# A change to a kernel

A Trainium2 kernel in raw Bass. Each change is traced through the code before it is run; then its result is given, and at the end why.

## The inputs

From the reference program:

~~~python
kernel_name = 'mk_gnn_ffn_d1_gnn_r32_30d5a1'
~~~

The reference program's inputs, by name, type and shape:

~~~text
x: float32 [3125, 256]
src: int32 [53125]
dst: int32 [53125]
edge_weight: float32 [53125]
L0_gnn_W1: float32 [256, 256]
L0_gnn_b1: float32 [256]
L0_gnn_W2: float32 [256, 256]
L0_gnn_b2: float32 [256]
L0_ffn_attention_mask: float32 [8, 1, 1, 128]
L0_ffn_wr: float32 [256, 1]
L0_ffn_br: float32 [1]
L0_ffn_w1: float32 [256, 1024]
L0_ffn_b1: float32 [1024]
L0_ffn_w2: float32 [1024, 256]
L0_ffn_b2: float32 [256]
~~~

## The kernel

This version passes the check below. Parts that the changes do not touch are left out, as marked.

~~~python
import concourse.bass as bass
from concourse import mybir
from contextlib import ExitStack
P = 128
N = 3125
D = 256
E = 53125
H = 1024
NB = -(-N // P)
NP = NB * P
KEEP = max(1, int(0.5 * N)) - 1
QT = -(-KEEP // P)
NCH = 5
TC = 84
assert NCH * TC * P >= E and TC % 12 == 0 and TC % 2 == 0
STEPS = TC + NB - 1
assert STEPS % 12 == 0 and STEPS <= P and TC < P
RING = TC // 2
U = 12
HG = U // 2
NS = 6
NG = TC // U
SG = STEPS // U
BG = 3
assert SG == 3 * BG and NG == 2 * BG + 1
EPS = 1e-5
BIG = 3.0e38
XP = 5
XB = NB // XP
LG = -(-NB // 4)
def build(nc, x, src, dst, w_edge, W1, b1, W2, b2, wr, br, fw1, fb1, fw2, fb2, out):
    f32 = mybir.dt.float32
    i32 = mybir.dt.int32
    bf16 = mybir.dt.bfloat16
    ALU = mybir.AluOpType
    ACT = mybir.ActivationFunctionType
    AX = mybir.AxisListType
    DVE = [mybir.EngineType.DVE]
    PE = [mybir.EngineType.PE]
    ctx = ExitStack()
    with ctx:
        def sb(name, shape, dt=f32):
            return ctx.enter_context(nc.sbuf_tensor(name, shape, dt))
        def sem(name):
            return ctx.enter_context(nc.semaphore(name))
        ego_rows = nc.dram_tensor("ego_rows", [NP, D], f32, kind="Internal").ap()
        xn2_rows = nc.dram_tensor("xn2_rows", [NP, D], f32, kind="Internal").ap()
        base_rows = nc.dram_tensor("base_rows", [NP, D], f32, kind="Internal").ap()
        X = sb("X", [P, NB, D])
        EGO = sb("EGO", [P, NB, D])
        SIDE = sb("SIDE", [P, NB + 1, D])
        ROWS = sb("ROWS", [P, RING * D])
        EDGE_SRC = sb("EDGE_SRC", [P, NCH * TC], i32)
        EDGE_DST = sb("EDGE_DST", [P, NCH * TC], i32)
        EDGE_W = sb("EDGE_W", [P, NCH * TC])
        OH = sb("OH", [P, NB * TC], bf16)
        CNT = sb("CNT", [P, NB * TC])
        IOTA = sb("IOTA", [P, (NB + 1) * P])
        IDENT = sb("IDENT", [P, P])
        LOWER = sb("LOWER", [P, P])
        BELOW = sb("BELOW", [P, P])
        ONES = sb("ONES", [P, P])
        ONESB = sb("ONESB", [P, P], bf16)
        ZEROB = sb("ZEROB", [P, NB], bf16)
        PIDX = sb("PIDX", [P, 1])
        W1S = sb("W1S", [P, 2, D])
        W2S = sb("W2S", [P, 2, D])
        BROW = sb("BROW", [3, 3, D])
        BREST = sb("BREST", [3, 3, D])
        BHI = sb("BHI", [3, 3, D], bf16)
        BPART = sb("BPART", [3, 3, D], bf16)
        FW1 = sb("FW1", [P, 2, H])
        FB1 = sb("FB1", [P, H // P])
        WRB = sb("WRB", [P, D])
        BRB = sb("BRB", [P, 1])
        BLK = sb("BLK", [P, TC], i32)
        POSF = sb("POSF", [P, TC])
        POSI = sb("POSI", [P, TC], i32)
        QR = sb("QR", [P, 2, TC], i32)
        QRF = sb("QRF", [P, 2, TC])
        KEYF = sb("KEYF", [P, TC])
        CX = sb("CX", [P, NB + 1])
        NCNT = sb("NCNT", [P, NB])
        BASE = sb("BASE", [P, NB])
        SM_I = sb("SM_I", [P, 4, NB + 1], i32)
        SM_F = sb("SM_F", [P, 8, NB + 1])
        STEPV = sb("STEPV", [P, 8])
        TAB = sb("TAB", [1, 2, STEPS], i32)
        TABP = sb("TABP", [1, 2, STEPS], i32)
        OHQ = sb("OHQ", [P, 2, HG, TC], bf16)
        PSEL = sb("PSEL", [P, U, P])
        PVAL = sb("PVAL", [P, U, 2 * TC])
        SKEY = sb("SKEY", [P, TC], i32)
        SHI = sb("SHI", [P, TC], i32)
        SDST = sb("SDST", [P, 2, TC], i32)
        SSRC = sb("SSRC", [P, 2, TC])
        SW = sb("SW", [P, 2, TC])
        SEL = sb("SEL", [P, 4, P])
        STAT = sb("STAT", [P, NB, 6])
        MV = sb("MV", [P, NB, 2])
        RS = sb("RS", [P, 4, NB])
        WT = sb("WT", [P, NB])
        perm_ps = ctx.enter_context(nc.psum_tensor("perm_ps", [P, 512], f32))
        step_ps = [ctx.enter_context(nc.psum_tensor(f"step_ps{i}", [P, 512], f32)) for i in range(2)]
        small_ps = ctx.enter_context(nc.psum_tensor("small_ps", [P, 512], f32))
        wide_ps = [ctx.enter_context(nc.psum_tensor(f"wide_ps{i}", [P, 512], f32)) for i in range(4)]
        def step_out(k):
            return (*step_ps, *wide_ps[0:2])[k % 4][:, 0:D]
# ... lines 109 to 125 left out
        s_dve = sem("s_dve")
        s_hist = sem("s_hist")
        s_base = sem("s_base")
        s_stepv = sem("s_stepv")
        s_tabmm = sem("s_tabmm")
        s_tab = sem("s_tab")
        s_posq = sem("s_posq")
        s_ohq = sem("s_ohq")
        s_pval = sem("s_pval")
        s_abs = sem("s_abs")
        s_perm = sem("s_perm")
# ... lines 137 to 177 left out
        XFLAT = X[:, :, :].rearrange("p b d -> p (b d)")
        WROW = XFLAT[:, 0:NP]
        BEATS = ROWS[:, 0:NP].bitcast(bf16).rearrange("p (k n) -> p k n", k=2)
        KSEL = ROWS[:, NP:2 * NP].rearrange("p (b m) -> p b m", b=NB)
        KVAL = ROWS[:, 2 * NP:2 * NP + NB * 2 * QT].rearrange("p (b k q) -> p b k q", b=NB, k=2)
        KOH = ROWS[:, 2 * NP + NB * 2 * QT:2 * NP + NB * 3 * QT].rearrange("p (b q) -> p b q", b=NB)
        TOK = ROWS[:, 0:8 * D]
        TOKT = ROWS[:, 8 * D:16 * D]
        HT = ROWS[:, 16 * D:32 * D].rearrange("p (k n) -> p k n", k=H // P)
        TBASE = ROWS[:, 32 * D:40 * D]
        YOUT = XFLAT[:, 0:8 * D]
        MIX = ROWS[:, 0:8 * D].rearrange("p (k m d) -> p k m d", k=4, m=2)
        MIXT = ROWS[:, 8 * D:12 * D].rearrange("p (k a n) -> p k a n", k=2, a=4)
        RELU = ROWS[:, 24 * D:32 * D].rearrange("p (k d) -> p k d", k=4)
        SCR = ROWS[:, 16 * D:(16 + XB) * D]
        NODE = sb("NODE", [P, NB])
        LATER = sb("LATER", [P, NB])
        BEATEN = sb("BEATEN", [P, 2, NB])
        SLOT = sb("SLOT", [P, QT])
        KEPT = sb("KEPT", [P, QT], i32)
        KEPTO = sb("KEPTO", [P, QT], i32)
        KEPTW = sb("KEPTW", [P, QT])
        KF = sb("KF", [P, 3, NB])
        KI = sb("KI", [P, 3, NB], i32)
        KQR = sb("KQR", [P, 2, NB])
        GROUPS = [list(range(q, min(q + 4, QT))) for q in range(0, QT, 4)]
        block = ctx.enter_context(nc.Block())
        @block.sync
        def _(sp):
# ... lines 207 to 213 left out
            sp.dma_start(W2S[:, :, :], W2.rearrange("(k p) n -> p k n", p=P)).then_inc(s_wts, 16)
            sp.dma_start(BROW[:, 0, :], bass.AP(tensor=b1.tensor, offset=0, ap=[[0, 3], [1, D]])).then_inc(s_wts, 16)
            sp.dma_start(BROW[:, 1, :], bass.AP(tensor=b2.tensor, offset=0, ap=[[0, 3], [1, D]])).then_inc(s_wts, 16)
            sp.dma_start(BROW[:, 2, :], bass.AP(tensor=fb2.tensor, offset=0, ap=[[0, 3], [1, D]])).then_inc(s_wts, 16)
            sp.dma_start(FW1[:, :, :], fw1.rearrange("(k p) n -> p k n", p=P)).then_inc(s_wts, 16)
            sp.dma_start(FB1[:, :], fb1).then_inc(s_wts, 16)
            sp.dma_start(WRB[:, :], bass.AP(tensor=wr.tensor, offset=0, ap=[[0, P], [1, D]])).then_inc(s_wts, 16)
            sp.dma_start(BRB[:, :], bass.AP(tensor=br.tensor, offset=0, ap=[[0, P], [1, 1]])).then_inc(s_wts, 16)
            ev = ego_rows.rearrange("(b p) d -> p b d", p=P)
            for i in range(XP):
# ... lines 224 to 241 left out
        def mix(pool, b, k):
            ego = EGO[:, bass.ds(b, 1), :].rearrange("p a d -> p (a d)")
            side = SIDE[:, bass.ds(b, 1), :].rearrange("p a d -> p (a d)")
            pool.tensor_tensor(MIX[:, k, 0, :], ego, side, ALU.add)
            pool.tensor_tensor(MIX[:, k, 1, :], ego, side, ALU.mult).then_inc(s_mix, 1)
        def base_sum(pool, at, n, i):
            pool.wait_ge(s_xn2, i + 1)
            pool.tensor_tensor(BASE2[:, bass.ds(at, n), :], X[:, bass.ds(at, n), :],
                               XN2[:, bass.ds(at, n), :], ALU.add).then_inc(s_sum2, 1)
# ... lines 251 to 309 left out
            def mix_group(i):
                for k in range(4):
                    pool.wait_ge(s_mixT_mm, i * 4 + k - 3)
                    mix(pool, i * 4 + k, k)
# ... lines 314 to 322 left out
            def store_kept(q):
                pool.wait_ge(s_y, q + 1)
                pool.indirect_dma_start(
                    out=out, out_offset=bass.IndirectOffsetOnAxis(ap=KEPTO[:, q:q + 1], axis=0),
                    in_=YOUT[:, (q % 8) * D:(q % 8 + 1) * D], in_offset=None,
                    bounds_check=NP - 1, oob_is_err=False).then_inc(s_out, 16)
# ... lines 329 to 354 left out
        def _(act):
            def permute_half(c, g, h, first=False, values=True):
# ... lines 357 to 359 left out
                for k in range(h * HG, (h + 1) * HG):
                    last = act.activation(PSEL[:, k, :], IOTA[:, 0:P], ACT.Abs, bias=QRF[:, 1, bass.ds(g * U + k, 1)])
                last.then_inc(s_abs, 1)
                if values:
                    act.wait_ge(s_ohq, n + 1)
# ... lines 365 to 371 left out
                act.activation(PSEL[:, h * HG:(h + 1) * HG, :], PSEL[:, h * HG:(h + 1) * HG, :], ACT.Relu,
                               scale=-1.0, bias=1.0).then_inc(s_perm, 1)
            act.wait_ge(s_posq, 1)
            for g in range(NG):
                for h in range(2):
# ... lines 377 to 381 left out
            with act.Fori(1, NCH) as c:
                act.wait_ge(s_posq, c + 1)
                with act.Fori(0, NG) as g:
                    for h in range(2):
                        permute_half(c, g, h)
            def copy_mix(b, k, first=False):
                act.wait_ge(s_mixT_mm, b + 1)
                if not first:
                    act.wait_ge(s_gnn, b - 1)
                act.activation(MIXT[:, k % 2, :, :].rearrange("p a n -> p (a n)"), step_ps[k % 2][:, :],
                               ACT.Copy).then_inc(s_mixT, 1)
            def relus(b, k, first=False):
                act.wait_ge(s_gnn, b + 1)
                if not first:
                    act.wait_ge(s_x2, b - 3)
                act.activation(RELU[:, k % 4, :], wide_ps[k % 4][:, :], ACT.Copy, scale=0.01).then_inc(s_relu, 1)
            def root(n, i):
                act.wait_ge(s_var2, i + 1)
                act.activation(RS[:, 1, 0:n], RS[:, 0, 0:n], ACT.Sqrt).then_inc(s_std2, 1)
# ... lines 401 to 438 left out
        def _(dve):
            chain = {"base": 0, "n": 0}
            def link(ins):
                chain["n"] += 1
                ins.then_inc(s_dve, 1)
                dve.wait_ge(s_dve, chain["base"] + chain["n"])
            def rsqrt_newton(v, s, y, t):
                link(nc.vector.reciprocal(y, s))
                link(nc.vector.tensor_tensor(t, y, y, ALU.mult))
                link(nc.vector.tensor_tensor(t, t, v, ALU.mult))
                link(nc.vector.tensor_scalar(t, t, -0.5, 1.5, ALU.mult, ALU.add))
                link(nc.vector.tensor_tensor(y, y, t, ALU.mult))
            oh = OH[:, :].rearrange("p (b t) -> p b t", b=NB)
            cnt = CNT[:, :].rearrange("p (b t) -> p b t", b=NB)
            def sort(c, par):
                start = chain["n"]
                e_src = EDGE_SRC[:, bass.ds(c * TC, TC)]
                e_dst = EDGE_DST[:, bass.ds(c * TC, TC)]
                nc.vector.scalar_tensor_tensor(KEYF[:, :], e_src, 4096.0, e_dst, ALU.mult, ALU.add)
                link(nc.vector.tensor_scalar(BLK[:, :], e_src, 7, None, ALU.logical_shift_right))
                link(nc.vector.tensor_tensor(oh, BLK[:, :].unsqueeze(1).to_broadcast([P, NB, TC]),
                                             IOTA[:, 0:NB].unsqueeze(2).to_broadcast([P, NB, TC]), ALU.is_equal))
                link(nc.vector.tensor_tensor_scan(CNT[:, :], OH[:, :], OH[:, :], 0.0, ALU.add, ALU.max))
                link(nc.vector.tensor_copy(CX[:, 1:NB + 1], cnt[:, :, TC - 1]))
                nc.vector.tensor_tensor(NCNT[:, :], CX[:, 1:NB + 1], CX[:, 0:NB], ALU.subtract).then_inc(s_hist, 1)
                dve.wait_ge(s_base, c + 1)
                link(nc.vector.scalar_tensor_tensor(BASE[:, :], small_ps[:, 0:NB], -1.0, CX[:, 0:NB],
                                                    ALU.add, ALU.subtract))
                nc.vector.tensor_copy(SM_F[:, 0, :], small_ps[:, 32:32 + NB + 1])
                link(nc.vector.tensor_copy(SM_I[:, 0, :], small_ps[:, 32:32 + NB + 1]))
                link(nc.vector.tensor_tensor(cnt, cnt, BASE[:, :].unsqueeze(2).to_broadcast([P, NB, TC]), ALU.add))
                link(nc.vector.tensor_tensor(CNT[:, :], CNT[:, :], OH[:, :], ALU.mult))
                link(nc.vector.tensor_reduce(POSF[:, :], cnt.rearrange("p b t -> p t b"), AX.X, ALU.add))
                link(nc.vector.tensor_copy(POSI[:, :], POSF[:, :]))
                nc.vector.tensor_scalar(QR[:, 0, :], POSI[:, :], 7, None, ALU.logical_shift_right)
                link(nc.vector.tensor_scalar(QR[:, 1, :], POSI[:, :], P - 1, None, ALU.bitwise_and))
                nc.vector.tensor_copy(QRF[:, 0, :], QR[:, 0, :])
                nc.vector.tensor_scalar(QRF[:, 1, :], QR[:, 1, :], -1.0, None, ALU.mult).then_inc(s_posq, 1)
                nc.vector.tensor_scalar(SM_I[:, 1, :], SM_I[:, 0, :], 7, None, ALU.logical_shift_right)
                link(nc.vector.tensor_scalar(SM_I[:, 2, :], SM_I[:, 0, :], P - 1, None, ALU.add))
                link(nc.vector.tensor_scalar(SM_I[:, 3, :], SM_I[:, 2, :], 7, None, ALU.logical_shift_right))
                nc.vector.tensor_tensor(SM_F[:, 1, 0:NB], SM_I[:, 3, 1:NB + 1], SM_I[:, 1, 0:NB], ALU.subtract)
                link(nc.vector.tensor_tensor(SM_F[:, 2, 0:NB], SM_F[:, 0, 1:NB + 1], SM_F[:, 0, 0:NB], ALU.is_gt))
                link(nc.vector.tensor_tensor(SM_F[:, 3, 0:NB], SM_F[:, 1, 0:NB], SM_F[:, 2, 0:NB], ALU.mult))
                link(nc.vector.tensor_tensor_scan(SM_F[:, 4, 0:NB], SM_F[:, 3, 0:NB], SM_F[:, 3, 0:NB], 0.0,
                                                  ALU.add, ALU.max))
                link(nc.vector.tensor_tensor(SM_F[:, 5, 0:NB], SM_I[:, 1, 0:NB], SM_F[:, 4, 0:NB], ALU.subtract))
                nc.vector.tensor_tensor(SM_F[:, 6, 0:NB], SM_F[:, 5, 0:NB], SM_F[:, 3, 0:NB], ALU.add)
                link(nc.vector.tensor_scalar(SM_F[:, 7, 0:NB], SM_F[:, 4, 0:NB], PIDX[:, 0:1], 0.0, ALU.is_le, ALU.add,
                                             accum_out=STEPV[:, 3:4]))
                link(nc.vector.scalar_tensor_tensor(SM_F[:, 5, 0:NB], IOTA[:, 0:NB], STEPV[:, 3:4], SM_F[:, 6, 0:NB],
                                                    ALU.is_equal, ALU.mult, accum_out=STEPV[:, 4:5]))
                link(nc.vector.tensor_scalar(STEPV[:, 5:6], STEPV[:, 4:5], PIDX[:, 0:1], None, ALU.add))
                link(nc.vector.tensor_scalar(STEPV[:, 0:1], STEPV[:, 5:6], float(TC - 1), None, ALU.min))
                link(nc.vector.tensor_scalar(STEPV[:, 6:7], STEPV[:, 0:1], float(RING), -float(RING), ALU.is_ge, ALU.mult))
                nc.vector.scalar_tensor_tensor(STEPV[:, 1:2], STEPV[:, 3:4], float(P), STEPV[:, 0:1], ALU.mult, ALU.add)
                link(nc.vector.tensor_tensor(STEPV[:, 7:8], STEPV[:, 6:7], STEPV[:, 0:1], ALU.add))
                nc.vector.tensor_scalar(STEPV[:, 2:3], STEPV[:, 7:8], float(D), None, ALU.mult).then_inc(s_stepv, 1)
                dve.wait_ge(s_tabmm, c + 1)
                tab = small_ps[0:1, 64:64 + 2 * STEPS].rearrange("p (k m) -> p k m", k=2)
                nc.vector.tensor_copy(TAB[:, par, :], tab[:, 0, :])
                nc.vector.tensor_copy(TABP[:, par, :], tab[:, 1, :]).then_inc(s_tab, 1)
                return chain["n"] - start
            def destination_tiles(c, g, h):
                dve.wait_ge(s_perm, (c * NG + g) * 2 + h - 1)
                if h:
                    dve.wait_ge(s_pval, (c + 1) * NG + g)
                nc.vector.tensor_tensor(OHQ[:, h, :, :], IOTA[:, 0:TC].unsqueeze(1).to_broadcast([P, HG, TC]),
                                        QRF[:, 0, bass.ds(g * U + h * HG, HG)].unsqueeze(2).to_broadcast([P, HG, TC]),
                                        ALU.is_equal).then_inc(s_ohq, 1)
            def key_values(c, g):
                n = (c * NG + g) * 2 + 1
                dve.wait_ge(s_ohq, n + 1)
                dve.wait_ge(s_perm_used, (n - 1) * HG + 1)
                nc.vector.tensor_tensor(PVAL[:, HG:U, 0:TC], OHQ[:, 1, :, :],
                                        KEYF[:, bass.ds(g * U + HG, HG)].unsqueeze(2).to_broadcast([P, HG, TC]),
                                        ALU.mult).then_inc(s_pval, 1)
            def wrap_up(c, par):
                start = chain["n"]
                dve.wait_ge(s_perm_used, (c + 1) * TC + 1)
                nc.vector.tensor_copy(SW[:, par, :], perm_ps[:, TC:2 * TC])
                link(nc.vector.tensor_copy(SKEY[:, :], perm_ps[:, 0:TC]))
                nc.vector.tensor_scalar(SDST[:, par, :], SKEY[:, :], 4095, None, ALU.bitwise_and)
                link(nc.vector.tensor_scalar(SHI[:, :], SKEY[:, :], 12, None, ALU.logical_shift_right))
                nc.vector.tensor_copy(SSRC[:, par, :], SHI[:, :]).then_inc(s_sorted, 1)
                return chain["n"] - start
            dve.wait_ge(s_edges, 48)
            dve.wait_ge(s_const, 8)
            nc.vector.memset(ONESB[:, :], 1.0)
            nc.vector.memset(ZEROB[:, :], 0.0)
            link(nc.vector.memset(CX[:, 0:1], 0.0))
            n_sort = sort(0, 0)
            def statistics(i):
                part = slice(i * XB, (i + 1) * XB)
                dve.wait_ge(s_xin[i], 16)
                for b in range(i * XB, (i + 1) * XB):
                    last = nc.vector.bn_stats(STAT[:, b, :], X[:, b, :])
                link(last)
                for b in range(i * XB, (i + 1) * XB):
                    last = nc.vector.bn_aggr(MV[:, b, :], STAT[:, b, :])
                link(last)
                nc.vector.tensor_scalar(RS[:, 0, part], MV[:, part, 1], EPS, None, ALU.add).then_inc(s_var, 1)
            def normalise(i):
                part = slice(i * XB, (i + 1) * XB)
                dve.wait_ge(s_std, i + 1)
                rsqrt_newton(RS[:, 0, part], RS[:, 1, part], RS[:, 2, part], RS[:, 3, part])
                for b in range(i * XB, (i + 1) * XB):
                    last = nc.vector.tensor_scalar(EGO[:, b, :], X[:, b, :], MV[:, b, 0:1], RS[:, 2, b:b + 1],
                                                   ALU.subtract, ALU.mult)
                last.then_inc(s_ego, 1)
            def first_tiles(h):
                if h >= 2:
                    dve.wait_ge(s_pval, h - 1)
                nc.vector.tensor_tensor(OHQ[:, h % 2, :, :], IOTA[:, 0:TC].unsqueeze(1).to_broadcast([P, HG, TC]),
                                        QRF[:, 0, h * HG:(h + 1) * HG].unsqueeze(2).to_broadcast([P, HG, TC]),
                                        ALU.is_equal).then_inc(s_ohq, 1)
            def first_values(h):
                dve.wait_ge(s_ohq, h + 1)
                if h >= 2:
                    dve.wait_ge(s_perm_used, (h - 1) * HG + 1)
                slots = slice(h % 2 * HG, (h % 2 + 1) * HG)
                nc.vector.tensor_tensor(PVAL[:, slots, 0:TC], OHQ[:, h % 2, :, :],
                                        KEYF[:, h * HG:(h + 1) * HG].unsqueeze(2).to_broadcast([P, HG, TC]), ALU.mult)
                nc.vector.tensor_tensor(PVAL[:, slots, TC:2 * TC], OHQ[:, h % 2, :, :],
                                        EDGE_W[:, h * HG:(h + 1) * HG].unsqueeze(2).to_broadcast([P, HG, TC]),
                                        ALU.mult).then_inc(s_pval, 1)
            dve.wait_ge(s_posq, 1)
            first_tiles(0)
            for g in range(NG):
# ... lines 568 to 576 left out
            before = chain["n"]
            per_chunk = n_sort + n_wrap
            dve.wait_ge(s_late_const, 2)
            def load_steps(par, m):
                v = nc.values_load_multi_w_load_instructions(
                    TAB[0:1, par, bass.ds(m, 4)], engines=DVE, min_val=0, max_val=NB * P + P - 1,
                    skip_runtime_bounds_check_because="from the step table")[1]
                return [((x & (P - 1)).with_bounds(min_val=0, max_val=TC - 1), (x >> 7).with_bounds(min_val=0, max_val=NB)) for x in v]
            def step_sel(m, s, tile, blk, par):
                if s >= 4:
                    dve.wait_ge(s_step, m + s - 3)
                nc.vector.tensor_scalar(SEL[:, s % 4, :], IOTA[:, bass.ds(blk * P, P)],
                                        SSRC[:, par, bass.ds(tile, 1)], SW[:, par, bass.ds(tile, 1)],
                                        ALU.is_equal, ALU.mult).then_inc(s_sel, 1)
            def step_add(m, s, blk):
                dve.wait_ge(s_step, m + s + 1)
                if s:
                    dve.wait_ge(s_added, m + s)
                part = SIDE[:, bass.ds(blk, 1), :].rearrange("p a d -> p (a d)")
                nc.vector.tensor_tensor(part, part, step_out(s), ALU.add).then_inc(s_added, 1)
            def body(c, par, g, tiles_of=None, permuted=0, ends=False, wrap=None):
                m = c * STEPS + g * U
                v = [load_steps(par, g * U)]
                for s in range(BG * U):
                    n, k = divmod(s, U)
                    step_sel(m, s, *v[s // 4][s % 4], par)
                    if s >= 2:
                        step_add(m, s - 2, v[(s - 2) // 4][(s - 2) % 4][1])
                    if s % 4 == 1 and s + 4 < BG * U:
                        v.append(load_steps(par, g * U + s + 3))
                    if s % HG == 1 and s < U * permuted:
                        if s < U * permuted - 2 * HG or not ends:
                            destination_tiles(tiles_of, g + n + 1, (s // HG) % 2)
                        if (s // HG) % 2 == 0:
                            key_values(tiles_of, g + n)
                    if wrap is not None and s == U:
                        wrap_up(*wrap)
                for s in (BG * U - 2, BG * U - 1):
                    step_add(m, s, v[-1][s % 4][1])
                dve.wait_ge(s_added, m + BG * U)
            def chunk(c, par, more):
                dve.wait_ge(s_tab, c + 1)
                dve.wait_ge(s_sorted, c + 1)
                if more:
                    chain["base"], chain["n"] = before + c * per_chunk, 0
                    sort(c + 1, 1 - par)
                    destination_tiles(c + 1, 0, 0)
                    destination_tiles(c + 1, 0, 1)
                    with dve.Fori(0, 2) as i:
                        body(c, par, i * BG, tiles_of=c + 1, permuted=BG)
                    body(c, par, 2 * BG, tiles_of=c + 1, permuted=1, ends=True, wrap=(c + 1, 1 - par))
                else:
                    with dve.Fori(0, 3) as i:
                        body(c, par, i * BG)
            with dve.Fori(0, (NCH - 1) // 2) as i:
                chunk(i * 2, 0, True)
                chunk(i * 2 + 1, 1, True)
            chunk(NCH - 1, 0, False)
            chain["base"], chain["n"] = before + (NCH - 1) * per_chunk, 0
            def residual(b, k, between=None):
                xb = X[:, bass.ds(b, 1), :].rearrange("p a d -> p (a d)")
                dve.wait_ge(s_relu, b + 1)
                nc.vector.tensor_tensor(RELU[:, k, :], RELU[:, k, :], wide_ps[k][:, :], ALU.max).then_inc(s_leak, 1)
                if between:
                    between(0)
# ... lines 642 to 652 left out
            def aggregate(n, i):
                dve.wait_ge(s_stat, i * 4 + n)
                dve.sem_inc(s_dve_seen, 1)
                for k in range(n):
                    last = nc.vector.bn_aggr(MV[:, k, :], STAT[:, k, :])
                link(last)
            def variances(n):
                nc.vector.tensor_scalar(RS[:, 0, 0:n], MV[:, 0:n, 1], EPS, None, ALU.add).then_inc(s_var2, 1)
            def newton(n, i, steps):
                v, r, y, t = (RS[:, k, 0:n] for k in range(4))
                for step in steps:
# ... lines 664 to 672 left out
                    else:
                        link(nc.vector.tensor_tensor(y, y, t, ALU.mult))
            def normalise2(at, k):
                b = bass.ds(at + k, 1)
                return nc.vector.tensor_scalar(XN2[:, b, :], X[:, b, :], MV[:, k, 0:1], RS[:, 2, k:k + 1],
                                               ALU.subtract, ALU.mult)
            def weight(at, k):
                b = bass.ds(at + k, 1)
                return nc.vector.scalar_tensor_tensor(SCR[:, k * D:(k + 1) * D],
                                                      XN2[:, b, :].rearrange("p a d -> p (a d)"),
                                                      1.0, WRB[:, :], ALU.mult, ALU.mult, accum_out=WT[:, b])
            def group_part(at, i, k, j):
                if (k, j) == (0, 0):
                    aggregate(4, i)
# ... lines 687 to 699 left out
                elif (k, j) == (2, 2):
                    normalise2(at, 2)
                    normalise2(at, 3).then_inc(s_xn2, 1)
                elif (k, j) == (3, 0):
                    dve.wait_ge(s_xn2, i + 1)
# ... lines 705 to 708 left out
                elif (k, j) == (3, 2):
                    weight(at, 3).then_inc(s_wt, 1)
                    dve.wait_ge(s_wt, i + 1)
            gbase, per_group = chain["base"], 1 + 5
# ... lines 713 to 730 left out
            nc.vector.scalar_tensor_tensor(SCR[:, 0:D], XN2[:, NB - 1, :], 1.0, WRB[:, :],
                                           ALU.mult, ALU.mult, accum_out=WT[:, NB - 1:NB]).then_inc(s_wt, 1)
            dve.wait_ge(s_wt, LG)
            link(nc.vector.tensor_scalar(WT[:, :], WT[:, :], BRB[:, 0:1], None, ALU.add))
# ... lines 735 to 741 left out
            for b in range(NB):
# ... lines 743 to 750 left out
                nc.vector.scalar_tensor_tensor(cmp[:, own], WROW[:, own], w, LOWER[:, :], ALU.is_le, ALU.mult,
                                               accum_out=BEATEN[:, 0, b:b + 1]).then_inc(s_beats, 1)
            dve.wait_ge(s_beats, NB)
            link(nc.vector.tensor_tensor(LATER[:, :], LATER[:, :], BEATEN[:, 0, :], ALU.subtract))
# ... lines 755 to 771 left out
            for i in range(XP):
                part = slice(i * XB, (i + 1) * XB)
                nc.vector.tensor_tensor(KSEL[:, part, :], IOTA[:, 0:P].unsqueeze(1).to_broadcast([P, XB, P]),
                                        KQR[:, 1, part].unsqueeze(2).to_broadcast([P, XB, P]),
                                        ALU.is_equal).then_inc(s_pack, 1)
            dve.wait_ge(s_pack_used, XP)
            nc.vector.tensor_copy(KEPT[:, :], perm_ps[:, 0:QT])
# ... lines 779 to 792 left out
        def _(pe):
            pe.wait_ge(s_const, 8)
            def sort(c):
                pe.wait_ge(s_hist, c + 1)
                nc.tensor.matmul(small_ps[:, 0:NB], LOWER[:, :], NCNT[:, :], start=True, stop=False)
                nc.tensor.matmul(small_ps[:, 0:NB], ONES[:, :], CX[:, 0:NB], start=False, stop=True)
                nc.tensor.matmul(small_ps[:, 32:32 + NB + 1], ONES[:, :], CX[:, :], start=True, stop=True).then_inc(s_base, 1)
                pe.wait_ge(s_stepv, c + 1)
                for k in range(2):
                    last = nc.tensor.matmul(small_ps[0:1, 64 + k * STEPS:64 + (k + 1) * STEPS], STEPV[:, k + 1:k + 2],
                                            IDENT[:, 0:STEPS], start=True, stop=True)
                last.then_inc(s_tabmm, 1)
            def permute_tile(c, g, k, start, stop, first_chunk=False):
                if k % HG == 0:
                    pe.wait_ge(s_perm, (c * NG + g) * 2 + k // HG + 1)
                    if first_chunk:
                        pe.wait_ge(s_pval, g * 2 + k // HG + 1)
                    elif k // HG == 1:
                        pe.wait_ge(s_pval, (c + 1) * NG + g + 1)
                nc.tensor.matmul(perm_ps[:, 0:2 * TC], PSEL[:, k, :], PVAL[:, k, :],
                                 start=start, stop=stop).then_inc(s_perm_used, 1)
            def load_tiles(par, g):
                return nc.values_load_multi_w_load_instructions(
                    TABP[0:1, par, bass.ds(g * U, U)], engines=PE, min_val=0, max_val=(RING - 1) * D,
                    skip_runtime_bounds_check_because="from the step table")[1]
            def body(c, par, g, gathered=BG, permuted=0, cn=None, start=False, stop=False):
                m = c * STEPS + g * U
                pe.sem_inc(s_pe_seen, 1)
                v = [load_tiles(par, g)]
                for s in range(BG * U):
                    n, k = divmod(s, U)
                    if n < permuted:
                        permute_tile(cn, g + n, k, start and s == 0, stop and s == U * permuted - 1)
                    if k == 4 and n + 1 < BG:
                        pe.sem_inc(s_pe_seen, 1)
                        v.append(load_tiles(par, g + n + 1))
                    if n < gathered:
                        pe.wait_ge(s_gather[k % NS], (c * (TC // NS) + (g + n) * (U // NS) + k // NS + 1) * 16)
                    pe.wait_ge(s_sel, m + s + 1)
                    if s >= 4:
                        pe.wait_ge(s_added, m + s - 3)
                    nc.tensor.matmul(step_out(s), SEL[:, s % 4, :], ROWS[:, bass.ds(v[n][k], D)],
                                     start=True, stop=True).then_inc(s_step, 1)
            def permutes(c, g, start, stop):
                for k in range(U):
                    permute_tile(c, g, k, start and k == 0, stop and k == U - 1, first_chunk=True)
            pe.sem_inc(s_perm_used, 1)
            sort(0)
            permutes(0, 0, True, False)
            with pe.Fori(1, NG - 1) as g:
                permutes(0, g, False, False)
            permutes(0, NG - 1, False, True)
            def chunk(c, par, more):
                pe.wait_ge(s_tab, c + 1)
                if more:
                    sort(c + 1)
                    pe.wait_ge(s_sorted, c + 1)
                    body(c, par, 0, permuted=BG, cn=c + 1, start=True)
                    body(c, par, BG, permuted=BG, cn=c + 1)
                    body(c, par, 2 * BG, gathered=1, permuted=1, cn=c + 1, stop=True)
                else:
                    with pe.Fori(0, 2) as i:
                        body(c, par, i * BG)
                    body(c, par, 2 * BG, gathered=1)
# ... lines 857 to 861 left out
            pe.wait_ge(s_bias, 7)
            def transposes(b, k, first=False):
                pe.wait_ge(s_mix, b + 1)
                if not first:
                    pe.wait_ge(s_mixT, b - 1)
                for m in range(2):
                    for h in range(2):
                        last = nc.tensor.transpose(step_ps[k % 2][:, (2 * m + h) * P:(2 * m + h + 1) * P],
                                                   MIX[:, k % 4, m, h * P:(h + 1) * P], IDENT[:, :])
                last.then_inc(s_mixT_mm, 1)
            def layers(b, k, first=False):
                pe.wait_ge(s_mixT, b + 1)
                if not first:
                    pe.wait_ge(s_leak, b - 3)
                for m, wm in enumerate((W1S, W2S)):
                    o = wide_ps[k % 4][:, m * D:(m + 1) * D]
                    for h in range(2):
                        nc.tensor.matmul(o, MIXT[:, k % 2, 2 * m + h, :], wm[:, h, :], start=(h == 0), stop=False)
                    last = nc.tensor.matmul(o, ONESB[0:3, :], BPART[0:3, m, :], start=False, stop=True)
                last.then_inc(s_gnn, 1)
            pe.wait_ge(s_added, NCH * STEPS)
            transposes(0, 0, True)
            for b in range(4):
# ... lines 885 to 893 left out
            for i in range(-(-NB // 4)):
                if i >= 4:
                    pe.wait_ge(s_wrow, i - 3)
                for n in range(min(4, NB - 4 * i)):
                    b = 4 * i + n
                    last = nc.tensor.transpose(wide_ps[i % 4][:, n * P:(n + 1) * P],
                                               WT[:, b:b + 1].to_broadcast([P, P]), IDENT[:, :])
                last.then_inc(s_wrow_mm, 1)
            pe.wait_ge(s_wrow, -(-NB // 4))
            nc.tensor.matmul(small_ps[:, 0:NB], ONESB[:, :], ZEROB[:, :], start=True, stop=False)
            for b in range(NB):
                pe.wait_ge(s_beats, b + 1)
                for i in range(b, NB):
                    last = nc.tensor.matmul(small_ps[:, i:i + 1], BEATS[:, b % 2, i * P:(i + 1) * P], ONESB[:, 0:1],
                                            start=False, stop=(b == NB - 1))
                last.then_inc(s_beats_used, 1)
            pe.wait_ge(s_rank, 1)
            nc.tensor.matmul(small_ps[:, 0:1], LOWER[:, :], KF[:, 2, NB - 1:NB], start=True, stop=True).then_inc(s_rank_mm, 1)
            for i in range(XP):
                pe.wait_ge(s_pack, i + 1)
                for b in range(i * XB, (i + 1) * XB):
                    last = nc.tensor.matmul(perm_ps[:, 0:2 * QT], KSEL[:, b, :], KVAL[:, b, :, :],
                                            start=(b == 0), stop=(b == NB - 1))
                last.then_inc(s_pack_used, 1)
            pairs = [(g, j) for g, tiles in enumerate(GROUPS) for j in range(0, len(tiles), 2)]
            def token_transposes(g):
                for pair, (gg, j) in enumerate(pairs):
                    if gg != g:
                        continue
                    if pair >= 2:
                        pe.wait_ge(s_tokT, pair - 1)
                    for n, q in enumerate(GROUPS[g][j:j + 2]):
                        pe.wait_ge(s_tokens[q % 4], 16 * (q // 4 + 1))
                        for h in range(2):
                            last = nc.tensor.transpose(step_ps[pair % 2][:, h * 256 + n * P:h * 256 + (n + 1) * P],
                                                       TOK[:, (q % 8) * D + h * P:(q % 8) * D + (h + 1) * P], IDENT[:, :])
                    last.then_inc(s_tokT_mm, 1)
            token_transposes(0)
            pe.wait_ge(s_fw2, 16)
            for g, tiles in enumerate(GROUPS):
# ... lines 934 to 936 left out
                for k in range(H // P):
                    at = g * (H // P) + k
                    if at >= 2:
                        pe.wait_ge(s_h, at - 1)
                    for h in range(2):
                        last = nc.tensor.matmul(wide_ps[k % 2][:, 0:n], FW1[:, h, k * P:(k + 1) * P], tokt[:, h, 0:n],
                                                start=(h == 0), stop=(h == 1))
                    last.then_inc(s_h_mm, 1)
                if g + 1 < len(GROUPS):
                    token_transposes(g + 1)
# ... lines 947 to 954 left out
_INS = ["x", "src", "dst", "edge_weight", "L0_gnn_W1", "L0_gnn_b1", "L0_gnn_W2", "L0_gnn_b2",
        "L0_ffn_wr", "L0_ffn_br", "L0_ffn_w1", "L0_ffn_b1", "L0_ffn_w2", "L0_ffn_b2"]
def kernel(**inputs):
# ... lines 958 to 964 left out
    def edges(v, fill):
        w = np.full((NCH * TC * P,), fill, v.dtype)
        w[:E] = v
        return w.reshape(P, NCH * TC)
# ... lines 969 to 979 left out
    ap = {k: nc.dram_tensor(f"in_{k}", v.shape, _mybir.dt.from_np(v.dtype), kind="ExternalInput").ap()
          for k, v in arrays.items()}
    out = nc.dram_tensor("out_rows", (NP, D), _mybir.dt.float32, kind="ExternalOutput").ap()
# ... lines 983 to 988 left out
~~~

## The check

Each version is built for the chip and then run in the instruction-level simulator with its race detector on. The run must end, and the outputs must be finite and agree with the reference within bounds. A version can fail by a data race, a semaphore race, a deadlock, NaN or inf, wrong values, a read of memory that it has not written, or a refusal by the build. The simulator fills memory that was never written with NaN and refuses most reads of bytes that still belong to an earlier tile.

## Change 1, to the kernel above

~~~diff
--- before.py
+++ after.py
@@ -14,11 +14,13 @@
 TC = 84
 assert NCH * TC * P >= E and TC % 12 == 0 and TC % 2 == 0
 STEPS = TC + NB - 1
-assert STEPS % 12 == 0 and STEPS <= P and TC < P
+assert STEPS % 12 == 0 and STEPS <= P and TC < P and (NB + 1) * P <= 4096
 RING = TC // 2
 U = 12
 HG = U // 2
 NS = 6
+CODE = 4096
+TABLE_STEPS = 13
 NG = TC // U
 SG = STEPS // U
 BG = 3
@@ -85,7 +87,8 @@
         SM_I = sb("SM_I", [P, 4, NB + 1], i32)
         SM_F = sb("SM_F", [P, 8, NB + 1])
         STEPV = sb("STEPV", [P, 8])
-        TAB = sb("TAB", [1, 2, STEPS], i32)
+        TAB = sb("TAB", [1, 2, SG // BG, -(-BG * U // 8) * 4], i32)
+        PACK = sb("PACK", [P, STEPS // 2])
         TABP = sb("TABP", [1, 2, STEPS], i32)
         OHQ = sb("OHQ", [P, 2, HG, TC], bf16)
         PSEL = sb("PSEL", [P, U, P])
@@ -126,7 +129,7 @@
         s_dve = sem("s_dve")
         s_hist = sem("s_hist")
         s_base = sem("s_base")
-        s_stepv = sem("s_stepv")
+        s_table = sem("s_table")
         s_tabmm = sem("s_tabmm")
         s_tab = sem("s_tab")
         s_posq = sem("s_posq")
@@ -450,7 +453,7 @@
                 link(nc.vector.tensor_tensor(y, y, t, ALU.mult))
             oh = OH[:, :].rearrange("p (b t) -> p b t", b=NB)
             cnt = CNT[:, :].rearrange("p (b t) -> p b t", b=NB)
-            def sort(c, par):
+            def sort(c):
                 start = chain["n"]
                 e_src = EDGE_SRC[:, bass.ds(c * TC, TC)]
                 e_dst = EDGE_DST[:, bass.ds(c * TC, TC)]
@@ -474,31 +477,52 @@
                 link(nc.vector.tensor_scalar(QR[:, 1, :], POSI[:, :], P - 1, None, ALU.bitwise_and))
                 nc.vector.tensor_copy(QRF[:, 0, :], QR[:, 0, :])
                 nc.vector.tensor_scalar(QRF[:, 1, :], QR[:, 1, :], -1.0, None, ALU.mult).then_inc(s_posq, 1)
-                nc.vector.tensor_scalar(SM_I[:, 1, :], SM_I[:, 0, :], 7, None, ALU.logical_shift_right)
-                link(nc.vector.tensor_scalar(SM_I[:, 2, :], SM_I[:, 0, :], P - 1, None, ALU.add))
-                link(nc.vector.tensor_scalar(SM_I[:, 3, :], SM_I[:, 2, :], 7, None, ALU.logical_shift_right))
-                nc.vector.tensor_tensor(SM_F[:, 1, 0:NB], SM_I[:, 3, 1:NB + 1], SM_I[:, 1, 0:NB], ALU.subtract)
-                link(nc.vector.tensor_tensor(SM_F[:, 2, 0:NB], SM_F[:, 0, 1:NB + 1], SM_F[:, 0, 0:NB], ALU.is_gt))
-                link(nc.vector.tensor_tensor(SM_F[:, 3, 0:NB], SM_F[:, 1, 0:NB], SM_F[:, 2, 0:NB], ALU.mult))
-                link(nc.vector.tensor_tensor_scan(SM_F[:, 4, 0:NB], SM_F[:, 3, 0:NB], SM_F[:, 3, 0:NB], 0.0,
-                                                  ALU.add, ALU.max))
-                link(nc.vector.tensor_tensor(SM_F[:, 5, 0:NB], SM_I[:, 1, 0:NB], SM_F[:, 4, 0:NB], ALU.subtract))
-                nc.vector.tensor_tensor(SM_F[:, 6, 0:NB], SM_F[:, 5, 0:NB], SM_F[:, 3, 0:NB], ALU.add)
-                link(nc.vector.tensor_scalar(SM_F[:, 7, 0:NB], SM_F[:, 4, 0:NB], PIDX[:, 0:1], 0.0, ALU.is_le, ALU.add,
-                                             accum_out=STEPV[:, 3:4]))
-                link(nc.vector.scalar_tensor_tensor(SM_F[:, 5, 0:NB], IOTA[:, 0:NB], STEPV[:, 3:4], SM_F[:, 6, 0:NB],
-                                                    ALU.is_equal, ALU.mult, accum_out=STEPV[:, 4:5]))
-                link(nc.vector.tensor_scalar(STEPV[:, 5:6], STEPV[:, 4:5], PIDX[:, 0:1], None, ALU.add))
-                link(nc.vector.tensor_scalar(STEPV[:, 0:1], STEPV[:, 5:6], float(TC - 1), None, ALU.min))
-                link(nc.vector.tensor_scalar(STEPV[:, 6:7], STEPV[:, 0:1], float(RING), -float(RING), ALU.is_ge, ALU.mult))
-                nc.vector.scalar_tensor_tensor(STEPV[:, 1:2], STEPV[:, 3:4], float(P), STEPV[:, 0:1], ALU.mult, ALU.add)
-                link(nc.vector.tensor_tensor(STEPV[:, 7:8], STEPV[:, 6:7], STEPV[:, 0:1], ALU.add))
-                nc.vector.tensor_scalar(STEPV[:, 2:3], STEPV[:, 7:8], float(D), None, ALU.mult).then_inc(s_stepv, 1)
+                return chain["n"] - start
+            def step_table(c, j):
+                if j:
+                    dve.wait_ge(s_table, c * TABLE_STEPS + j)
+                if j == 0:
+                    nc.vector.tensor_scalar(SM_I[:, 1, :], SM_I[:, 0, :], 7, None, ALU.logical_shift_right)
+                    last = nc.vector.tensor_scalar(SM_I[:, 2, :], SM_I[:, 0, :], P - 1, None, ALU.add)
+                elif j == 1:
+                    last = nc.vector.tensor_scalar(SM_I[:, 3, :], SM_I[:, 2, :], 7, None, ALU.logical_shift_right)
+                elif j == 2:
+                    nc.vector.tensor_tensor(SM_F[:, 1, 0:NB], SM_I[:, 3, 1:NB + 1], SM_I[:, 1, 0:NB], ALU.subtract)
+                    last = nc.vector.tensor_tensor(SM_F[:, 2, 0:NB], SM_F[:, 0, 1:NB + 1], SM_F[:, 0, 0:NB], ALU.is_gt)
+                elif j == 3:
+                    last = nc.vector.tensor_tensor(SM_F[:, 3, 0:NB], SM_F[:, 1, 0:NB], SM_F[:, 2, 0:NB], ALU.mult)
+                elif j == 4:
+                    last = nc.vector.tensor_tensor_scan(SM_F[:, 4, 0:NB], SM_F[:, 3, 0:NB], SM_F[:, 3, 0:NB], 0.0,
+                                                        ALU.add, ALU.max)
+                elif j == 5:
+                    last = nc.vector.tensor_tensor(SM_F[:, 5, 0:NB], SM_I[:, 1, 0:NB], SM_F[:, 4, 0:NB], ALU.subtract)
+                elif j == 6:
+                    nc.vector.tensor_tensor(SM_F[:, 6, 0:NB], SM_F[:, 5, 0:NB], SM_F[:, 3, 0:NB], ALU.add)
+                    last = nc.vector.tensor_scalar(SM_F[:, 7, 0:NB], SM_F[:, 4, 0:NB], PIDX[:, 0:1], 0.0, ALU.is_le,
+                                                   ALU.add, accum_out=STEPV[:, 3:4])
+                elif j == 7:
+                    last = nc.vector.scalar_tensor_tensor(SM_F[:, 5, 0:NB], IOTA[:, 0:NB], STEPV[:, 3:4],
+                                                          SM_F[:, 6, 0:NB], ALU.is_equal, ALU.mult,
+                                                          accum_out=STEPV[:, 4:5])
+                elif j == 8:
+                    last = nc.vector.tensor_scalar(STEPV[:, 5:6], STEPV[:, 4:5], PIDX[:, 0:1], None, ALU.add)
+                elif j == 9:
+                    last = nc.vector.tensor_scalar(STEPV[:, 0:1], STEPV[:, 5:6], float(TC - 1), None, ALU.min)
+                elif j == 10:
+                    nc.vector.scalar_tensor_tensor(STEPV[:, 1:2], STEPV[:, 3:4], float(P), STEPV[:, 0:1],
+                                                   ALU.mult, ALU.add)
+                    last = nc.vector.tensor_scalar(STEPV[:, 6:7], STEPV[:, 0:1], float(RING), -float(RING),
+                                                   ALU.is_ge, ALU.mult)
+                elif j == 11:
+                    last = nc.vector.tensor_tensor(STEPV[:, 7:8], STEPV[:, 6:7], STEPV[:, 0:1], ALU.add)
+                else:
+                    last = nc.vector.tensor_scalar(STEPV[:, 2:3], STEPV[:, 7:8], float(D), None, ALU.mult)
+                last.then_inc(s_table, 1)
+            def store_table(c, par):
                 dve.wait_ge(s_tabmm, c + 1)
-                tab = small_ps[0:1, 64:64 + 2 * STEPS].rearrange("p (k m) -> p k m", k=2)
-                nc.vector.tensor_copy(TAB[:, par, :], tab[:, 0, :])
-                nc.vector.tensor_copy(TABP[:, par, :], tab[:, 1, :]).then_inc(s_tab, 1)
-                return chain["n"] - start
+                nc.vector.tensor_copy(TAB[:, par, :, 0:BG * U // 2],
+                                      small_ps[0:1, 64:64 + STEPS // 2].rearrange("p (n m) -> p n m", n=SG // BG))
+                nc.vector.tensor_copy(TABP[:, par, :], small_ps[0:1, 64 + STEPS:64 + 2 * STEPS]).then_inc(s_tab, 1)
             def destination_tiles(c, g, h):
                 dve.wait_ge(s_perm, (c * NG + g) * 2 + h - 1)
                 if h:
@@ -527,7 +551,12 @@
             nc.vector.memset(ONESB[:, :], 1.0)
             nc.vector.memset(ZEROB[:, :], 0.0)
             link(nc.vector.memset(CX[:, 0:1], 0.0))
-            n_sort = sort(0, 0)
+            nc.vector.scalar_tensor_tensor(PACK[:, :], IDENT[:, 1:STEPS:2], float(CODE), IDENT[:, 0:STEPS:2],
+                                           ALU.mult, ALU.add)
+            n_sort = sort(0)
+            for j in range(TABLE_STEPS):
+                step_table(0, j)
+            store_table(0, 0)
             def statistics(i):
                 part = slice(i * XB, (i + 1) * XB)
                 dve.wait_ge(s_xin[i], 16)
@@ -577,11 +606,14 @@
             before = chain["n"]
             per_chunk = n_sort + n_wrap
             dve.wait_ge(s_late_const, 2)
-            def load_steps(par, m):
+            def load_steps(par, row, q):
+                n = min(4, BG * U // 2 - 4 * q)
                 v = nc.values_load_multi_w_load_instructions(
-                    TAB[0:1, par, bass.ds(m, 4)], engines=DVE, min_val=0, max_val=NB * P + P - 1,
+                    TAB[0:1, par, bass.ds(row, 1), 4 * q:4 * q + n].rearrange("p a m -> p (a m)"),
+                    engines=DVE, min_val=0, max_val=CODE * CODE - 1,
                     skip_runtime_bounds_check_because="from the step table")[1]
-                return [((x & (P - 1)).with_bounds(min_val=0, max_val=TC - 1), (x >> 7).with_bounds(min_val=0, max_val=NB)) for x in v]
+                return [((x >> at & (P - 1)).with_bounds(min_val=0, max_val=TC - 1),
+                         (x >> at + 7 & 31).with_bounds(min_val=0, max_val=NB)) for x in v for at in (0, 12)]
             def step_sel(m, s, tile, blk, par):
                 if s >= 4:
                     dve.wait_ge(s_step, m + s - 3)
@@ -594,40 +626,46 @@
                     dve.wait_ge(s_added, m + s)
                 part = SIDE[:, bass.ds(blk, 1), :].rearrange("p a d -> p (a d)")
                 nc.vector.tensor_tensor(part, part, step_out(s), ALU.add).then_inc(s_added, 1)
-            def body(c, par, g, tiles_of=None, permuted=0, ends=False, wrap=None):
+            def body(c, par, row, tiles_of=None, permuted=0, ends=False, wrap=None):
+                g = row * BG
                 m = c * STEPS + g * U
-                v = [load_steps(par, g * U)]
+                v = load_steps(par, row, 0)
                 for s in range(BG * U):
-                    n, k = divmod(s, U)
-                    step_sel(m, s, *v[s // 4][s % 4], par)
+                    n = s // U
+                    step_sel(m, s, *v[s], par)
                     if s >= 2:
-                        step_add(m, s - 2, v[(s - 2) // 4][(s - 2) % 4][1])
-                    if s % 4 == 1 and s + 4 < BG * U:
-                        v.append(load_steps(par, g * U + s + 3))
+                        step_add(m, s - 2, v[s - 2][1])
+                    if s % 8 == 5 and s + 3 < BG * U:
+                        v += load_steps(par, row, s // 8 + 1)
                     if s % HG == 1 and s < U * permuted:
                         if s < U * permuted - 2 * HG or not ends:
                             destination_tiles(tiles_of, g + n + 1, (s // HG) % 2)
                         if (s // HG) % 2 == 0:
                             key_values(tiles_of, g + n)
-                    if wrap is not None and s == U:
-                        wrap_up(*wrap)
+                    if wrap is not None:
+                        if s == U:
+                            wrap_up(*wrap)
+                        if s % 2 == 0 and s // 2 < TABLE_STEPS:
+                            step_table(wrap[0], s // 2)
+                        if s == BG * U - 1:
+                            store_table(*wrap)
                 for s in (BG * U - 2, BG * U - 1):
-                    step_add(m, s, v[-1][s % 4][1])
+                    step_add(m, s, v[s][1])
                 dve.wait_ge(s_added, m + BG * U)
             def chunk(c, par, more):
                 dve.wait_ge(s_tab, c + 1)
                 dve.wait_ge(s_sorted, c + 1)
                 if more:
                     chain["base"], chain["n"] = before + c * per_chunk, 0
-                    sort(c + 1, 1 - par)
+                    sort(c + 1)
                     destination_tiles(c + 1, 0, 0)
                     destination_tiles(c + 1, 0, 1)
                     with dve.Fori(0, 2) as i:
-                        body(c, par, i * BG, tiles_of=c + 1, permuted=BG)
-                    body(c, par, 2 * BG, tiles_of=c + 1, permuted=1, ends=True, wrap=(c + 1, 1 - par))
+                        body(c, par, i, tiles_of=c + 1, permuted=BG)
+                    body(c, par, 2, tiles_of=c + 1, permuted=1, ends=True, wrap=(c + 1, 1 - par))
                 else:
                     with dve.Fori(0, 3) as i:
-                        body(c, par, i * BG)
+                        body(c, par, i)
             with dve.Fori(0, (NCH - 1) // 2) as i:
                 chunk(i * 2, 0, True)
                 chunk(i * 2 + 1, 1, True)
@@ -797,11 +835,11 @@
                 nc.tensor.matmul(small_ps[:, 0:NB], LOWER[:, :], NCNT[:, :], start=True, stop=False)
                 nc.tensor.matmul(small_ps[:, 0:NB], ONES[:, :], CX[:, 0:NB], start=False, stop=True)
                 nc.tensor.matmul(small_ps[:, 32:32 + NB + 1], ONES[:, :], CX[:, :], start=True, stop=True).then_inc(s_base, 1)
-                pe.wait_ge(s_stepv, c + 1)
-                for k in range(2):
-                    last = nc.tensor.matmul(small_ps[0:1, 64 + k * STEPS:64 + (k + 1) * STEPS], STEPV[:, k + 1:k + 2],
-                                            IDENT[:, 0:STEPS], start=True, stop=True)
-                last.then_inc(s_tabmm, 1)
+            def table(c):
+                pe.wait_ge(s_table, (c + 1) * TABLE_STEPS)
+                nc.tensor.matmul(small_ps[0:1, 64:64 + STEPS // 2], STEPV[:, 1:2], PACK[:, :], start=True, stop=True)
+                nc.tensor.matmul(small_ps[0:1, 64 + STEPS:64 + 2 * STEPS], STEPV[:, 2:3],
+                                 IDENT[:, 0:STEPS], start=True, stop=True).then_inc(s_tabmm, 1)
             def permute_tile(c, g, k, start, stop, first_chunk=False):
                 if k % HG == 0:
                     pe.wait_ge(s_perm, (c * NG + g) * 2 + k // HG + 1)
@@ -815,7 +853,7 @@
                 return nc.values_load_multi_w_load_instructions(
                     TABP[0:1, par, bass.ds(g * U, U)], engines=PE, min_val=0, max_val=(RING - 1) * D,
                     skip_runtime_bounds_check_because="from the step table")[1]
-            def body(c, par, g, gathered=BG, permuted=0, cn=None, start=False, stop=False):
+            def body(c, par, g, gathered=BG, permuted=0, cn=None, start=False, stop=False, table_of=None):
                 m = c * STEPS + g * U
                 pe.sem_inc(s_pe_seen, 1)
                 v = [load_tiles(par, g)]
@@ -823,6 +861,8 @@
                     n, k = divmod(s, U)
                     if n < permuted:
                         permute_tile(cn, g + n, k, start and s == 0, stop and s == U * permuted - 1)
+                    if table_of is not None and s == 30:
+                        table(table_of)
                     if k == 4 and n + 1 < BG:
                         pe.sem_inc(s_pe_seen, 1)
                         v.append(load_tiles(par, g + n + 1))
@@ -838,6 +878,7 @@
                     permute_tile(c, g, k, start and k == 0, stop and k == U - 1, first_chunk=True)
             pe.sem_inc(s_perm_used, 1)
             sort(0)
+            table(0)
             permutes(0, 0, True, False)
             with pe.Fori(1, NG - 1) as g:
                 permutes(0, g, False, False)
@@ -849,7 +890,7 @@
                     pe.wait_ge(s_sorted, c + 1)
                     body(c, par, 0, permuted=BG, cn=c + 1, start=True)
                     body(c, par, BG, permuted=BG, cn=c + 1)
-                    body(c, par, 2 * BG, gathered=1, permuted=1, cn=c + 1, stop=True)
+                    body(c, par, 2 * BG, gathered=1, permuted=1, cn=c + 1, stop=True, table_of=c + 1)
                 else:
                     with pe.Fori(0, 2) as i:
                         body(c, par, i * BG)
~~~

### Trace

1. The diff, in order.
- Assert: `(NB + 1) * P <= 4096`. New constants `CODE = 4096` and `TABLE_STEPS = 13`.
- `TAB` becomes [1, 2, 3, 20] i32. `PACK` [P, 54] f32 is new.
- `s_stepv` is replaced by `s_table`.
- `sort` loses `par` and its table part. `step_table(c, j)` holds that arithmetic over SM_I, SM_F and STEPV, with waits on `s_table`. `store_table` copies small_ps to TAB and TABP.
- The DVE prologue builds PACK, then runs 13 table steps and a store.
- `load_steps` unpacks two steps per word. `body` takes `row`, loads every 8 steps and interleaves the table.
- PE: `table(c)` is split from `sort`, called after `sort(0)` and at `s == 30` of the third body.

2. Sizes. NB = 25, STEPS = 108, RING = 42, BG*U = 36, SG/BG = 3. The assert gives 3328 <= 4096. TAB has -(-36//8)*4 = 20 words per row, of which 18 are used. TAB shrinks from 864 to 480 bytes and PACK adds 216, so SBUF use does not grow.

3. Does the packed value stay exact? `PACK` takes `IDENT[:, 1:STEPS:2]` times 4096 plus `IDENT[:, 0:STEPS:2]`, both 54 columns. The matmul with `STEPV[:, 1:2]` yields 4096*v[2j+1] + v[2j]. The largest v is 25*128 + 83 = 3283, so the word is at most 3283*4097 = 13,450,451, below 2^24. Each output has only two nonzero terms. The unchanged permute sends 24-bit keys `src*4096 + dst` through the same kind of fp32 matmul, so the magnitude is no new demand. Rows 108..127 of PACK are zero and STEPV is written on all partitions, so no NaN enters.

4. Unpacking. In Python `+` binds before `>>`, and `>>` before `&`. `x >> at + 7 & 31` is (x >> (at+7)) & 31. For at = 0 that is bits 7..11; for at = 12, bits 19..23. The block number 25 fits in 5 bits. `x >> at & (P - 1)` takes bits 0..6 or 12..18, the tile. The comprehension emits the even step, then the odd, matching PACK. `max_val` is 2^24-1, and the bounds 83 and 25 hold.

5. Are all 36 steps loaded before use? q = 0 gives 8 entries. `s % 8 == 5 and s + 3 < 36` fires at s = 5, 13, 21, 29 with q = 1, 2, 3, 4. Entry 8 is first used at s = 8, entry 32 at s = 32. At q = 4, n = min(4, 18-16) = 2, giving entries 32..35. Words 18 and 19 of each row are neither written nor read. The tail uses `v[34]` and `v[35]`.

6. Table layout. `small_ps[0:1, 64:118]` split (3, 18) goes to `TAB[:, par, :, 0:18]`, shape [1,3,18] on both sides. Row r, word w holds steps 36r+2w and 36r+2w+1, which is what body row r reads. TABP takes columns 172..279, exactly what the second matmul writes. All columns lie inside one 512-column bank, and a single-input VectorE read of PSUM into SBUF is legal.

7. The `s_table` counts. Chunk c adds 13. `step_table(c, j)` waits for 13c + j, meaning every earlier j is complete. At c = 0, j = 10 the wait is 10 and j = 9 has made it 10, so STEPV[:,0] is ready. At c = 1, j = 1 the wait is 14, j = 0 makes 14. PE `table(c)` waits 13(c+1). Only DVE increments, so no foreign increment can meet a wait.

8. Dependences by j. j0 writes SM_I 1 and 2; j1 reads 2; j2 reads 3 and 1; j3 reads F1 and F2; j4 F3; j5 F4; j6 F5, F3, F4; j7 F6 and STEPV 3; j8 STEPV 4; j9 STEPV 5; j10 STEPV 3 and 0; j11 STEPV 6 and 0; j12 STEPV 7. Where two instructions share a step, the second carries the increment; the Trainium skill's PSUM page calls the VectorE queue strict FIFO, and both results are read only after that later increment. j7 overwrites F5 after j6 has completed. j0 has no wait, but its input, row 0 of SM_I, comes from `sort`, whose linked copy was waited.

9. Can the next chunk overwrite operands early? STEPV 1 and 2 are read by PE in `table`; DVE then waits `s_tabmm >= c + 1` in `store_table` before any later chunk's table. SM rows of chunk c are all consumed by then. Closed by `dve.wait_ge(s_tabmm, c + 1)`.

10. The link chain. `sort` has fewer links, but n_sort is still its own count, and `step_table` uses no link. `before` is read after the prologue. Each chunk with more adds n_sort plus one wrap, as `per_chunk` states.

11. Who writes IDENT before the PACK instruction? DVE has passed `s_const >= 8`. PE used IDENT in the old `sort(0)` with only `s_const >= 8` and waits fed by DVE, so 8 covers it. PACK is written before all 13 increments PE waits for. Both SBUF inputs start at partition 0.

12. Deadlock in the prologue? PE `sort(0)` needs s_hist, then gives s_base; DVE finishes `sort(0)` and gives 13; PE `table(0)` gives s_tabmm 1; DVE stores. No cycle.

13. Third body. DVE issues j = s/2 at s = 0..24; at s = 12 `wrap_up` precedes j6, after permutes PE issues by its s = 11. PE reaches `table` before step 30, having met `s_sel >= m + 30`, so DVE has issued sel 29 and all 13 table steps. DVE stores at s = 35 after step_add 33, which needs PE step 33, beyond the table. Its wait is for s_tabmm c + 2 with wrap[0] = c + 1, and `table(c + 1)` supplies it. No cycle.

14. Bank small_ps. DVE's base reads precede its table steps, so PE's table writes follow them. PE `sort(c + 1)` is issued after `s_tab >= c + 1`, whose increment sits on the last of the two store copies. The accumulation group in columns 0..24 is closed before a table `start=True`. No collision.

15. TAB and TABP parity. The store fills 1-par while chunk c reads par. Readers of 1-par belong to chunk c-1; PE has since issued chunk c's steps and `table`, and DVE waited on s_tabmm from it. Chunk c+1 waits `s_tab >= c + 2` on both engines before loading. Chunk 3 stores the table of chunk 4 with parity 0, which `chunk(NCH - 1, 0, False)` reads.

16. The left-out parts of `gathers` and `permute_half` are not printed; the changed buffers show no printed use there.

17. Weighing: no fault found. The riskiest new access is the late overwrite and read of the table through small_ps, closed by `dve.wait_ge(s_tabmm, c + 1)` and by `pe.wait_ge(s_tab, c + 1)`. The remaining doubt is the builder's handling of the longer register expressions. The forecast is a pass.

Verdict before the run: it passes the check (chance of passing: 88 in 100).

### Result

The version failed with a data race.

~~~text
RaceCondition: Single-core race (core 0)
READ(QRF) without proper synchronization with prior op WRITE(QRF) which is DVE instruction #208, but this READ is only synchronized with DVE instructions through #207.
Prior Instruction I-3315 : DVE TensorCopy wait:S[s_dve]>=R[DVE_tmp_3312] out=[dt.float32@QRF_set:[[168, 128], [1, 84]]] in=[dt.int32@QR_set:[[168, 128], [1, 84]]] 
Current Instruction I-3324 : DVE TensorTensor wait:S[s_perm]>=R[DVE_tmp_3321] out=[dt.bfloat16@OHQ_set:[[1008, 128], [1, 504]]] in=[dt.float32@IOTA_set:[[3328, 128], [0, 6], [1, 84]], dt.float32@QRF_set:[[168, 128], [1, 6], [0, 84]]] op=AluOpType.is_equal  update:S[s_ohq]++1
~~~

## Trying a fix

The message names instruction #208, a DVE TensorCopy that writes `QRF[:, 0, :]`, and I-3324, the TensorTensor in `destination_tiles` that reads it into `OHQ` with only #207 known complete. In `sort` the last `link` before that copy is on the `QR[:, 1, :]` line; neither QRF write is waited for by DVE. Before the change, links of the table arithmetic followed in `sort`. Moving them to `step_table` set the fault off: `sort(c + 1)` now returns straight into `destination_tiles(c + 1, 0, 0)`, whose `s_perm` wait concerns older ACT work. The prologue has its own `dve.wait_ge(s_posq, 1)`. A repair must wait for an increment at or after the copy, or put an explicit drain before the read. The second QRF write already gives `s_posq`, once per chunk, so waiting there needs no new count and covers every caller.

~~~diff
--- before.py
+++ after.py
@@ -478,4 +478,5 @@
                 nc.vector.tensor_copy(QRF[:, 0, :], QR[:, 0, :])
                 nc.vector.tensor_scalar(QRF[:, 1, :], QR[:, 1, :], -1.0, None, ALU.mult).then_inc(s_posq, 1)
+                dve.wait_ge(s_posq, c + 1)
                 return chain["n"] - start
             def step_table(c, j):
~~~

The wait follows the increment on the same engine, so it cannot deadlock, and it orders both QRF writes before `destination_tiles`. `s_posq` reaches c + 1 once `sort(c)` finishes, and `chain` keeps its count because no link is added. The remaining risk is a second race in the later body, where `step_table` and `store_table` run for the first time inside a loop; their printed waits appear complete. Chance of passing: 86 in 100.

The patched version passed the check.

The run confirms that waiting for `s_posq` at c + 1 inside `sort` removes the race and that nothing behind it fails the check; the patched version was not run on a chip. It cures the fault. In `chunk` the next DVE instruction is the reader, so only overlap with that read goes. In the prologue it also holds `step_table(0, 0)`, which reads no QRF; a wait in `chunk` before `destination_tiles(c + 1, 0, 0)` would spare that.

## Why change 1 failed

The deciding rule comes from the message and from the Trainium skill's VectorE page: DVE program order does not make a same-engine read-after-write safe. Before the change, the first link of the table arithmetic after the QRF writes made DVE wait for a later DVE completion, and so for both of them.

The page measured stale reads between consecutive ops on trn2 and says that one intervening DVE op removes them. The `QRF[:, 1, :]` write intervenes here, so harm on a chip is unclear.

The trace in hindsight. No step visited the reads of QRF. Step 10 treated the removed links as a count only: "`sort` has fewer links, but n_sort is still its own count". It never asked which unlinked writes those waits had been covering. Step 8 applied that question to results inside the table steps, but not to the new end of `sort`.

The prologue showed what to look for: it has `dve.wait_ge(s_posq, 1)` before `first_tiles(0)`, while `chunk` has no such wait before its first `destination_tiles`. Step 17's "no fault found" fell with this. The packing arithmetic and the table counts of steps 3 to 7 hold.

To carry over. When linked instructions are moved out of a DVE routine, list the unlinked writes that came before them and find the wait that now covers each one before its first DVE reader. An increment awaited only by another engine does not do it, unless DVE then waits for a signal that the engine gives after its own wait.
